# Shared-expert gate/up product for the first block moved into the last attention trip, split into halves, with output-projection, logits and exp reordering around it

A Trainium2 kernel in raw Bass, reviewed for correctness before it was run.

## The reference

~~~python
import numpy as np
import jax
import jax.numpy as jnp
def _softmax(x, axis=-1):
    return jax.nn.softmax(x, axis=axis)
def _gelu(x):
    return jax.nn.gelu(x, approximate=True)
def _silu(x):
    return jax.nn.silu(x)
def _sigmoid(x):
    return jax.nn.sigmoid(x)
def _layernorm(x, axis=-1, eps=1e-05):
    m = jnp.mean(x, axis=axis, keepdims=True)
    v = jnp.var(x, axis=axis, keepdims=True)
    return (x - m) / jnp.sqrt(v + eps)
def _scatter_add(tgt, idx, src, axis=0):
    return tgt.at[idx].add(src)
def _segment_sum(src, seg, n):
    return jax.ops.segment_sum(src, seg, n)
kernel_name = 'mk_xattn_ffn_d1_seqx_r4_265f0b'
def setup_inputs(seed: int=0):
    np.random.seed(seed)
    _w = jnp.asarray
    def _rec_inputs():
        import jax
        import jax.numpy as jnp
        _rk = jax.random.key(seed)
        x = 7.22e-05 + 1 * jax.random.normal(jax.random.fold_in(_rk, 1), (8, 112, 512), jnp.float32)
        _lenS = 112 - jax.random.randint(jax.random.fold_in(_rk, 7), (8,), 0, max(1, 112 // 4) + 1, jnp.int32)
        _lenS2 = 375 - jax.random.randint(jax.random.fold_in(_rk, 8), (8,), 0, max(1, 375 // 4) + 1, jnp.int32)
        _ctx_512P = jax.random.normal(jax.random.fold_in(_rk, 11), (8, 16, 128), jnp.float32)
        _ctx_512c = jax.random.dirichlet(jax.random.fold_in(_rk, 511), 0.3 * jnp.ones((16,), jnp.float32), (8, 375))
        _ctx_512t = jnp.einsum('bsk,bkd->bsd', _ctx_512c, _ctx_512P)
        _ctx_512t = _ctx_512t * jax.lax.rsqrt(jnp.mean(jnp.square(_ctx_512t)) + 1e-12) * 0.953939
        ctx_512 = -0.000514642 + 1.00011 * (_ctx_512t + 0.3 * jax.random.normal(jax.random.fold_in(_rk, 611), (8, 375, 128), jnp.float32))
        return (x, ctx_512)
    x, ctx_512 = _rec_inputs()
    def _L0_xattn_setup():
        import jax, jax.numpy as jnp
        import numpy as np
        B, S, H, NH, L = (2, 512, 512, 16, 128)
        HD = H // NH
        key = jax.random.key(seed)
        k1, k2, k3, k4, k5 = jax.random.split(key, 5)
        scale = 0.02
        return {'q': jax.random.normal(k1, (B, S, H), dtype=jnp.float32), 'latent_kv': jax.random.normal(k2, (B, S, L), dtype=jnp.float32), 'Wq': jax.random.normal(k3, (H, H), dtype=jnp.float32) * scale, 'Wkv_expand': jax.random.normal(k4, (2 * H, L), dtype=jnp.float32) * scale, 'Wout': jax.random.normal(k5, (H, H), dtype=jnp.float32) * scale}
    _L0_xattn_all = _L0_xattn_setup()
    _L0_xattn_in = {k: v for k, v in _L0_xattn_all.items() if k in ('Wq', 'Wkv_expand', 'Wout')}
    del _L0_xattn_all
    def _L0_ffn_setup():
        import jax, jax.numpy as jnp
        import numpy as np
        TOP_K = 2
        key = jax.random.key(seed)
        ks = jax.random.split(key, 6)
        B, S, H, F, E = (1, 512, 512, 352, 8)
        Fs = 2 * F
        std = jnp.float32(0.02)
        return {'hidden_states': jax.random.normal(ks[0], (B, S, H), jnp.float32), 'gate_weight': jax.random.normal(ks[1], (E, H), jnp.float32) * std, 'gate_up_weights': jax.random.normal(ks[2], (E, 2 * F, H), jnp.float32) * std, 'down_weights': jax.random.normal(ks[3], (E, H, F), jnp.float32) * std, 'shared_gate_up': jax.random.normal(ks[4], (2 * Fs, H), jnp.float32) * std, 'shared_down': jax.random.normal(ks[5], (H, Fs), jnp.float32) * std}
    _L0_ffn_all = _L0_ffn_setup()
    _L0_ffn_in = {k: v for k, v in _L0_ffn_all.items() if k in ('gate_weight', 'gate_up_weights', 'down_weights', 'shared_gate_up', 'shared_down')}
    del _L0_ffn_all
    return {'x': x, 'ctx_512': ctx_512, 'L0_xattn_Wq': _L0_xattn_in['Wq'], 'L0_xattn_Wkv_expand': _L0_xattn_in['Wkv_expand'], 'L0_xattn_Wout': _L0_xattn_in['Wout'], 'L0_ffn_gate_weight': _L0_ffn_in['gate_weight'], 'L0_ffn_gate_up_weights': _L0_ffn_in['gate_up_weights'], 'L0_ffn_down_weights': _L0_ffn_in['down_weights'], 'L0_ffn_shared_gate_up': _L0_ffn_in['shared_gate_up'], 'L0_ffn_shared_down': _L0_ffn_in['shared_down']}
def reference(x, ctx_512, L0_xattn_Wq, L0_xattn_Wkv_expand, L0_xattn_Wout, L0_ffn_gate_weight, L0_ffn_gate_up_weights, L0_ffn_down_weights, L0_ffn_shared_gate_up, L0_ffn_shared_down):
    import jax
    import jax.numpy as jnp
    def _L0_xattn_ref(q, latent_kv, Wq, Wkv_expand, Wout):
        import jax, jax.numpy as jnp
        import numpy as np
        B, S, H, NH, L = (2, 512, 512, 16, 128)
        HD = H // NH
        b, sq, _ = q.shape
        sk = latent_kv.shape[1]
        qp = q @ Wq.T
        kv = latent_kv @ Wkv_expand.T
        k, v = jnp.split(kv, 2, axis=-1)
        qh = qp.reshape(b, sq, NH, HD).transpose(0, 2, 1, 3)
        kh = k.reshape(b, sk, NH, HD).transpose(0, 2, 1, 3)
        vh = v.reshape(b, sk, NH, HD).transpose(0, 2, 1, 3)
        inv_sqrt_d = 1.0 / jnp.sqrt(jnp.float32(HD))
        scores = jnp.einsum('bhqd,bhkd->bhqk', qh, kh) * inv_sqrt_d
        causal = jnp.tril(jnp.ones((sq, sk), dtype=bool))
        scores = jnp.where(causal, scores, jnp.finfo(scores.dtype).min)
        attn = jax.nn.softmax(scores, axis=-1)
        out = jnp.einsum('bhqk,bhkd->bhqd', attn, vh)
        out = out.transpose(0, 2, 1, 3).reshape(b, sq, H)
        return out @ Wout.T
    def _L0_ffn_ref(hidden_states, gate_weight, gate_up_weights, down_weights, shared_gate_up, shared_down):
        import jax, jax.numpy as jnp
        import numpy as np
        TOP_K = 2
        B, S, H = hidden_states.shape
        E, twoF, _ = gate_up_weights.shape
        F = twoF // 2
        T = B * S
        x = hidden_states.reshape(T, H)
        logits = x @ gate_weight.T
        scores = jax.nn.softmax(logits, axis=-1)
        topk_w, topk_idx = jax.lax.top_k(scores, TOP_K)
        combine = jnp.zeros((T, E), x.dtype).at[jnp.arange(T)[:, None], topk_idx].add(topk_w)
        gu = jnp.einsum('th,efh->tef', x, gate_up_weights)
        act = jax.nn.silu(gu[..., :F]) * gu[..., F:]
        y = jnp.einsum('tef,te,ehf->th', act, combine, down_weights)
        Fs = shared_gate_up.shape[0] // 2
        sgu = x @ shared_gate_up.T
        sact = jax.nn.silu(sgu[:, :Fs]) * sgu[:, Fs:]
        y = y + sact @ shared_down.T
        return y.reshape(B, S, H)
    x = x + _L0_xattn_ref(_layernorm(x, axis=-1), ctx_512, L0_xattn_Wq, L0_xattn_Wkv_expand, L0_xattn_Wout)
    x = x + _L0_ffn_ref(_layernorm(x, axis=-1), L0_ffn_gate_weight, L0_ffn_gate_up_weights, L0_ffn_down_weights, L0_ffn_shared_gate_up, L0_ffn_shared_down)
    return x
_drawn_inputs = setup_inputs
def setup_inputs(seed=0):
    import zlib
    import numpy as np
    out = dict(_drawn_inputs(seed))
    spreads = {}
    factors = {'L0_xattn_Wq': 8.0,
     'L0_ffn_gate_weight': 5.505,
     'L0_ffn_gate_up_weights': 4.622,
     'L0_ffn_down_weights': 4.645,
     'L0_ffn_shared_gate_up': 3.661,
     'L0_ffn_shared_down': 3.662}
    for name, (base, spread) in spreads.items():
        noise = np.random.default_rng([zlib.crc32(name.encode()), seed]).standard_normal(out[name].shape)
        drawn = base * np.exp(spread * noise) if base else spread * noise
        out[name] = jnp.asarray(drawn.astype(out[name].dtype))
    for name, factor in factors.items():
        out[name] = (out[name] * factor).astype(out[name].dtype)
    return out
~~~

## The kernel before

This version passed the check below.

Parts that the change does not touch are left out, as marked.

~~~python
import numpy as np
import concourse.bass as bass
from concourse import mybir
from concourse.alu_op_type import AluOpType as ALU
ACT = mybir.ActivationFunctionType
F32 = mybir.dt.float32
U32 = mybir.dt.uint32
I32 = mybir.dt.int32
F32R = mybir.dt.float32r
AX = mybir.AxisListType
P = 128
LN_EPS = 1e-5
MASKED = -3.0e38
class SbufMap:
    def __init__(self, nc):
        self.nc = nc
        self.at = -(-nc.sbuf_base // 32) * 32
    def region(self, nbytes):
        start, self.at = self.at, self.at + -(-nbytes // 32) * 32
        assert self.at <= self.nc.sbuf_usable_end, self.at
        return start
    def tensor(self, name, shape, dtype=F32):
# ... lines 23 to 29 left out
def build(nc, x, ctxT, wqT, wkvT, woT, gateT, guT, dnT, sguT, sdnT, out):
    NB, SQ, H = x.shape
    L = ctxT.shape[0]
    C = H // P
    HD = 32
    NH = H // HD
    R = P // HD
    E = guT.shape[0]
    F = dnT.shape[1]
    FS = sdnT.shape[0]
    T = NB * SQ
    TOPK = 2
    NT = (TOPK * T + E * (P - 1)) // P
    FK = [(k, min(P, F - k)) for k in range(0, F, P)]
    FSK = [(k, min(P, FS - k)) for k in range(0, FS, P)]
    NJ = len(FSK)
    SCALE = float(np.float32(1.0) / np.sqrt(np.float32(HD)))
    assert L == P and NT == 21 and NB == 8 and R == 4
    m = SbufMap(nc)
    GU, DN = C * 2 * F, len(FK) * H
# ... lines 50 to 64 left out
    BLK = 4
    NBLK = NB // BLK
    W = BLK * SQ
    sh = [shared_at, shared_end]
    w_sg, w_sg2 = zip(*(loaded_and_split(sh, f"w_sg{i}", [P, C, 2 * P]) for i in range(2)))
    sg_end = sh[0]
    act_at = shared_end - 2 * 4 * 2 * H - 3 * 4 * W
    act_s, act_s2, silu_s = [None] * NBLK, [None] * NBLK, [None] * NBLK
    act0_at = small[0]
    for t, cursor in enumerate((small, [act_at, shared_end])):
# ... lines 75 to 84 left out
    ctx, ctx2 = loaded_and_split(att, "ctx", [P, NB, SQ])
    mask = m.inside(att, "mask", [SQ, C, SQ])
    xn = [m.inside(att, f"xn{i}", [SQ, H]) for i in range(2)]
    xnT = (m.inside(att, "xnT_hi", [P, C, W], F32R), m.inside(att, "xnT_lo", [P, C, W], F32R))
    qT = [m.inside(att, f"qT{i}", [P, C, W]) for i in range(NBLK)]
    kT = [m.inside(att, f"kT{i}", [P, C, W]) for i in range(NBLK)]
    v_sb = m.inside(att, "v_sb", [SQ, H])
    score_at = [sg_end, shared_end - 2 * 4 * 2 * H]
# ... lines 93 to 95 left out
    oT = tuple(nc.alloc_sbuf_tensor_at(f"oT_{part}", [P, C, SQ], F32R, offset=at)
               for part, at in (("hi", act0_at), ("lo", act0_at + 4 * W)))
    x2T = (nc.alloc_sbuf_tensor_at("x2T_hi", [P, C, T], F32R, offset=x2T_at),
           nc.alloc_sbuf_tensor_at("x2T_lo", [P, C, T], F32R, offset=wq_at))
    keep = [att[0], wq_at]
    keep_from = keep[0]
# ... lines 102 to 152 left out
    bank = [nc.alloc_psum_tensor(f"bank{i}", [P, 512], F32) for i in range(8)]
    S = bank[0:4]
    A, B, CC, D = bank[4:8]
    xs_dram = nc.dram_tensor("xs_dram", [NT * P, H], F32, kind="Internal")
    ys_dram = nc.dram_tensor("ys_dram", [NT * P, H], F32, kind="Internal")
    names = (
        "x0 xrest wq wkv wo wgate ctx wsg0 wsg1 wsd0 wsd1 we we_late "
        "const zt sel zero "
        "ctx_hi ctx_lo wkv_hi wkv_lo wq_hi wq_lo wo_hi wo_lo wg_hi wg_lo wsg_hi wsg_lo wsd_hi wsd_lo "
        "bs1 st1 rs1a rs1b xn T1 xnT_hi xnT_lo Q QT K KT V Vs "
        "S ms mask exp rr prob prob3 PT probT O oT_hi oT_lo "
        "op x1 bs2 st2 rs2a rs2b x2n T2 x2T_hi x2T_lo "
        "lgT lgs lg rt rtc lexp trip rank pos scat "
        "sg ssil sact sact_hi sact_lo sdn sres "
        "pad pad_act xin Tx xs_hi xs_lo gu_hi gu_lo dn_hi dn_hi2 dn_lo dn_lo2 eg esil eact Ta aT_hi aT_lo edn ey yst fin out").split()
    s = {n: nc.alloc_semaphore(f"s_{n}") for n in names}
    s_gat = [nc.alloc_semaphore(f"s_gat{b}") for b in range(NB)]
# ... lines 170 to 174 left out
    with nc.Block() as block:
        @block.sync
        def _(sp):
# ... lines 178 to 184 left out
            def load_sg(j):
                k, w = FSK[j]
                for n in range(2):
                    sp.dma_start(w_sg[j % 2][:, :, n * w:(n + 1) * w], sguT[:, :, n * FS + k:n * FS + k + w])\
                        .then_inc(s[f"wsg{j % 2}"], 16)
            def load_sd(j):
                k, w = FSK[j]
                sp.dma_start(w_sd[j % 2][0:w, :], sdnT[k:k + w, :]).then_inc(s[f"wsd{j % 2}"], 16)
            for j in range(2):
# ... lines 194 to 207 left out
            def next_sg(j):
                sp.wait_ge(s["sg"], NBLK * (j - 1))
                load_sg(j)
            def next_sd(j):
# ... lines 212 to 232 left out
            next_sd(5)
            sp.wait_ge(s["sg"], NBLK * NJ)
            for e in range(E - n_late, E):
                load_dn(e, s["we_late"])
# ... lines 237 to 257 left out
        def _(pool):
            cnt = [0]
            def own(ins):
                cnt[0] += 1
                ins.then_inc(s["sel"], 1)
                pool.wait_ge(s["sel"], cnt[0])
            own(pool.memset(ident[:, :], 0.0))
# ... lines 265 to 267 left out
            pool.memset(zeros[:, :], 0.0).then_inc(s["zt"], 1)
            own(pool.memset(mask[:, :, :], 0.0))
            pool.affine_select(out=mask[:, :, :], in_=mask[:, :, :], compare_op=ALU.is_ge, fill=MASKED, base=0,
                               pattern=[[0, C], [-1, SQ]], channel_multiplier=1).then_inc(s["const"], 1)
            pool.wait_ge(s["const"], 3)
# ... lines 273 to 324 left out
                    pool.wait_ge(s["edn"], len(FK) * i)
                pool.tensor_copy(dn2[0][0:w, 2, :], last).then_inc(s["dn_hi2"], 1)
                wait_alone(pool, s["dn_hi2"], i + 1)
                pool.tensor_tensor(dn2[1][0:w, 2, :], last, dn2[0][0:w, 2, :].bitcast(F32), ALU.subtract)\
                    .then_inc(s["dn_lo2"], 1)
                wait_alone(pool, s["dn_hi"], 2 * (i + 1))
                pool.tensor_tensor(dn2[1][:, 1, :], w_dn[:, bass.ds(e * DN + H, H)], dn2[0][:, 1, :].bitcast(F32),
                                   ALU.subtract).then_inc(s["dn_lo2"], 1)
            assert len(FK) == 3
            pool.wait_ge(s["pos"], 3)
            pool.wait_ge(s["we"], 16 * (3 * E - 2 * n_late))
            pool.wait_ge(s["we_late"], 16 * 2 * n_late)
            pool.wait_ge(s["sdn"], NB * NJ)
            rest = FK[-1][1]
            for t in (dn2[0], dn2[1]):
                pool.memset(t[rest:P, len(FK) - 1, :].bitcast(F32), 0.0).then_inc(s["pad"], 1)
            pool.wait_ge(s["pad"], 2)
            dn_parts(0, first=True)
            with pool.Fori(1, NT) as i:
                dn_parts(i)
            pool.wait_ge(s["yst"], 16 * NT)
            for b in range(NB):
                for k in range(TOPK):
                    pool.indirect_dma_start(
                        out=y_tok[:, b, k, :], out_offset=None, in_=ys_dram[:, :],
                        in_offset=bass.IndirectOffsetOnAxis(ap=slot_i[:, k, b:b + 1], axis=0)).then_inc(s_gat[b], 16)
        @block.tensor
        def _(pe):
            def transposes(dst, src):
                for c in range(C):
                    ins = pe.transpose(dst[:, c * SQ:(c + 1) * SQ], src[:, c * P:(c + 1) * P], ident[0:SQ, 0:SQ])
                return ins
            def product(dst, terms, start=True, stop=True):
                passes = [(a[i], b[j]) for a, b in terms for i, j in ((1, 0), (0, 1), (0, 0))]
                for n, (a, b) in enumerate(passes):
                    ins = pe.matmul(dst, a, b, start=start and n == 0, stop=stop and n == len(passes) - 1)
                return ins
            def both(pair, *at):
                return tuple(t[at] for t in pair)
            every = slice(None)
            def t1(n, bank_):
                pe.wait_ge(s["xn"], n + 1)
                transposes(bank_, xn[n % 2]).then_inc(s["T1"], 1)
            def q_proj(k, j, bank_):
                product(bank_[:, 0:W], [(both(w_q2, every, c, slice(j * P, (j + 1) * P)), both(xnT, every, c, every))
                                        for c in range(C)]).then_inc(s["Q"], 1)
            def k_proj(k, j, bank_):
                product(bank_[:, 0:W], [(both(w_kv2, every, slice(j * P, (j + 1) * P)),
                                         both(ctx2, every, slice(k * BLK, (k + 1) * BLK), every))]).then_inc(s["K"], 1)
            def v_proj(n):
                product(A[0:SQ, :], [(both(ctx2, every, n, every), both(w_kv2, every, slice(H, 2 * H)))])\
                    .then_inc(s["V"], 1)
            def out_proj(n, first, last):
                pe.wait_ge(s["oT_hi"], n + 1)
                pe.wait_ge(s["oT_lo"], n + 1)
                ins = product(D[0:SQ, :], [(both(oT, every, c, every), both(w_o2, every, c, every))
                                           for c in range(first, last)], first == 0, last == C)
                if last == C:
                    ins.then_inc(s["op"], 1)
            def t2(n):
                pe.wait_ge(s["x2n"], n + 1)
                for c in range(C):
                    ins = pe.transpose(B[:, c * SQ:(c + 1) * SQ], x2n[:, n, c * P:(c + 1) * P], ident[0:SQ, 0:SQ])
                ins.then_inc(s["T2"], 1)
            def scores(b):
                k, cols = b // BLK, slice(b % BLK * SQ, (b % BLK + 1) * SQ)
                pe.wait_ge(s["QT"], C * (k + 1))
                pe.wait_ge(s["KT"], C * (k + 1))
                for c in range(C):
                    for r in range(R):
                        rows = slice(HD * r, HD * (r + 1))
                        ins = pe.matmul(S[r][0:SQ, c * SQ:(c + 1) * SQ], qT[k][rows, c, cols], kT[k][rows, c, cols],
                                        start=True, stop=True)
                        if c == C - 1:
                            ins.then_inc(s["S"], 1)
            pe.wait_ge(s["const"], 3)
            for what in ("ctx_hi", "ctx_lo", "wkv_hi", "wkv_lo"):
                pe.wait_ge(s[what], 1)
            for j in range(C):
                k_proj(0, j, bank[4 + j])
            for n in range(BLK):
                t1(n, S[n])
            for what, value in (("wq_hi", 1), ("wq_lo", 1), ("xnT_hi", BLK), ("xnT_lo", BLK)):
                pe.wait_ge(s[what], value)
            for j in range(C):
                pe.wait_ge(s["KT"], j + 1)
                q_proj(0, j, bank[4 + j])
            scores(0)
            for n in range(BLK, NB):
                pe.wait_ge(s["QT"], n - BLK + 1)
                t1(n, bank[n])
            pe.wait_ge(s["xnT_hi"], BLK + 1)
            pe.wait_ge(s["xnT_lo"], BLK + 1)
            v_proj(0)
            pe.wait_ge(s["xnT_hi"], NB)
            pe.wait_ge(s["xnT_lo"], NB)
            def fill(j):
                q_proj(1, j, D)
                k_proj(1, j, CC)
            fill(0)
            for b in range(NB):
                if b + 1 < NB:
                    pe.wait_ge(s["mask"], R * (b + 1))
                    scores(b + 1)
                if 1 <= b + 1 < C:
                    pe.wait_ge(s["QT"], C + b + 1)
                    if b >= 2:
                        pe.wait_ge(s["x1"], b - 1)
                    pe.wait_ge(s["KT"], C + b + 1)
                    if b >= 1:
                        pe.wait_ge(s["oT_hi"], b)
                        pe.wait_ge(s["oT_lo"], b)
                    fill(b + 1)
                if b >= 2:
                    t2(b - 2)
                for r in range(R):
                    if r == 1 and b >= 1:
                        pe.wait_ge(s["QT"], C * NBLK if b >= C - 1 else C + b + 2)
                        if b >= 2:
                            pe.wait_ge(s["x1"], b - 1)
                        if b == 1:
                            pe.wait_ge(s["wo_hi"], 1)
                            pe.wait_ge(s["wo_lo"], 1)
                        out_proj(b - 1, 0, 2)
                    if r == 3 and b >= 1:
                        out_proj(b - 1, 2, 3)
                    if r < R - 1:
                        pe.wait_ge(s["prob"], (R - 1) * b + r + 1)
                    else:
                        pe.wait_ge(s["prob3"], b + 1)
                    if r == 0:
                        pe.wait_ge(s["Vs"], b + 1)
                    if r == 1 and b >= 2:
                        pe.wait_ge(s["x2T_hi"], b - 1)
                        pe.wait_ge(s["x2T_lo"], b - 1)
                    if r >= 2:
                        pe.wait_ge(s["probT"], R * b + r - 1)
                    for c in range(C):
                        ins = pe.transpose((A, B)[r % 2][0:SQ, c * SQ:(c + 1) * SQ], prob[r][:, c, :],
                                           ident[0:SQ, 0:SQ])
                    ins.then_inc(s["PT"], 1)
                if b >= 1:
                    out_proj(b - 1, 3, C)
                pe.wait_ge(s["KT"], C * NBLK if b >= C - 1 else C + b + 2)
                for h in range(NH):
                    r, c = h % R, h // R
                    if c == 0:
                        pe.wait_ge(s["probT"], R * b + r + 1)
                    ins = pe.matmul(CC[HD * r:HD * (r + 1), c * SQ:(c + 1) * SQ], v_sb[:, h * HD:(h + 1) * HD],
                                    probT[r][:, c, :], start=True, stop=True)
                ins.then_inc(s["O"], 1)
                if b + 1 < NB:
                    v_proj(b + 1)
            t2(NB - 2)
            pe.wait_ge(s["x1"], NB - 1)
            out_proj(NB - 1, 0, C)
            def shared_gu(j, t):
                k, w = FSK[j]
                n = NBLK * j + t
                dst = (S[2 * t], S[2 * t + 1])
                if t == 0:
                    pe.wait_ge(s["wsg_hi"], j + 1)
                    pe.wait_ge(s["wsg_lo"], j + 1)
                if j >= 1:
                    pe.wait_ge(s["sact"], n - NBLK + 1)
                cols = slice(t * W, (t + 1) * W)
                for f0 in range(0, 2 * w, P):
                    ins = product(dst[f0 // P][:, 0:W], [(both(w_sg2[j % 2], every, c, slice(f0, f0 + P)),
                                                          both(x2T, every, c, cols)) for c in range(C)])
                ins.then_inc(s["sg"], 1)
            out_bank = (B, CC, D, A)
            def shared_down(j, t):
                k, w = FSK[j]
                pe.wait_ge(s["wsd_hi"], j + 1)
                pe.wait_ge(s["wsd_lo"], j + 1)
                pe.wait_ge(s["sact_hi"], NBLK * j + t + 1)
                pe.wait_ge(s["sact_lo"], NBLK * j + t + 1)
                for i in range(BLK):
                    n = NB * j + t * BLK + i
                    if n >= BLK:
                        pe.wait_ge(s["sres"], n - BLK + 1)
                    if n == BLK - 1:
                        pe.wait_ge(s["rt"], 1)
                    if n == NB + BLK - 1:
                        pe.wait_ge(s["pos"], 2)
                    product(out_bank[i][0:SQ, :], [(both(act_s2[t], slice(0, w), slice(i * SQ, (i + 1) * SQ)),
                                                    both(w_sd2[j % 2], slice(0, w), every))]).then_inc(s["sdn"], 1)
            def logits(t):
                product((CC, D)[t][0:E, 0:W], [(both(w_gate2, every, c, every), both(x2T, every, c, slice(t * W, (t + 1) * W)))
                                               for c in range(C)]).then_inc(s["lgT"], 1)
            pe.wait_ge(s["mask"], R * NB)
            shared_gu(0, 0)
            pe.wait_ge(s["x2T_hi"], NB - 1)
            pe.wait_ge(s["x2T_lo"], NB - 1)
            t2(NB - 1)
            pe.wait_ge(s["oT_lo"], NB)
            pe.wait_ge(s["wg_hi"], 1)
            pe.wait_ge(s["wg_lo"], 1)
            logits(0)
            pe.wait_ge(s["x2T_hi"], NB)
            pe.wait_ge(s["x2T_lo"], NB)
            shared_gu(0, 1)
            pe.wait_ge(s["x1"], NB)
            logits(1)
            shared_gu(1, 0)
            pe.wait_ge(s["lgs"], NBLK)
            for b in range(NB):
                ins = pe.transpose(A[0:SQ, b * E:(b + 1) * E], lgT[:, b * SQ:(b + 1) * SQ], ident[0:E, 0:E])
            ins.then_inc(s["lg"], 1)
            shared_down(0, 0)
            shared_gu(1, 1)
            shared_down(0, 1)
            shared_gu(2, 0)
            pe.wait_ge(s["trip"], 1)
            pe.wait_ge(s["sres"], NB)
            pe.matmul(A[0:SQ, 0:NB * E], tri[:, :], picked[:, 0:NB, :], start=True, stop=False)
            pe.matmul(A[0:SQ, 0:NB * E], ones[:, 0:SQ], before[:, 0:NB, :], start=False, stop=True).then_inc(s["rank"], 1)
            pe.matmul(A[:, NB * E:(NB + 1) * E], ones[:, :], before[:, NB, :], start=True, stop=True)\
                .then_inc(s["rank"], 1)
            shared_down(1, 0)
            shared_gu(2, 1)
            shared_down(1, 1)
            for j in range(3, NJ):
                shared_gu(j, 0)
                shared_down(j - 1, 0)
                shared_gu(j, 1)
                shared_down(j - 1, 1)
            shared_down(NJ - 1, 0)
            shared_down(NJ - 1, 1)
            def gate_up(i):
                pe.wait_ge(s["xs_hi"], i + 1)
                pe.wait_ge(s["xs_lo"], i + 1)
                for c in range(C):
                    pe.wait_ge(s["gu_hi"], C * i + c + 1)
                    pe.wait_ge(s["gu_lo"], C * i + c + 1)
                    for n, (x_, w_) in enumerate(((0, 1), (0, 0), (1, 0))):
                        for dst, f0 in ((S[0], 0), (S[1], F)):
                            ins = pe.matmul(dst[:, 0:F], xsT[x_][:, c, :], gu2[w_][:, c, f0:f0 + F],
                                            start=c == 0 and n == 0, stop=c == C - 1 and n == 2)
                    ins.then_inc(s["eg"], 1)
            def t_x(i):
                pe.wait_ge(s["xin"], 16 * i + 16)
                for c in range(C):
                    ins = pe.transpose(S[2][:, c * P:(c + 1) * P], xs_in[:, c * P:(c + 1) * P], ident[:, :])
                ins.then_inc(s["Tx"], 1)
            def down(i):
                pe.wait_ge(s["aT_hi"], i + 1)
                pe.wait_ge(s["aT_lo"], i + 1)
                for j in range(len(FK)):
                    if j == 0:
                        pe.wait_ge(s["dn_hi"], 2 * (i + 1))
                        pe.wait_ge(s["dn_lo"], i + 1)
                    else:
                        pe.wait_ge(s["dn_lo2"], 2 * (i + 1))
                    product(A[:, :], [(both(actT_e, every, j, every), both(dn2, every, j, every))],
                            j == 0, j == len(FK) - 1).then_inc(s["edn"], 1)
            def t_act(i):
                pe.wait_ge(s["eact"], i + 1)
                for j in range(len(FK)):
                    ins = pe.transpose(S[3][:, j * P:(j + 1) * P], act_e[:, j * P:(j + 1) * P], ident[:, :])
                ins.then_inc(s["Ta"], 1)
            t_x(0)
            gate_up(0)
            t_x(1)
            pe.wait_ge(s["sres"], NB * NJ)
            pe.wait_ge(s["pad"], 2)
            pe.wait_ge(s["pad_act"], 1)
            t_act(0)
            gate_up(1)
            t_x(2)
            down(0)
            t_act(1)
            with pe.Fori(2, NT - 1) as i:
                gate_up(i)
                t_x(i + 1)
# ... lines 600 to 606 left out
            pe.wait_ge(s["ey"], NT - 1)
            down(NT - 1)
        @block.scalar
        def _(act):
            def copy_out(dst, src, sem):
                act.activation(dst, src, ACT.Copy).then_inc(s[sem], 1)
            def as_chunks(b, w=SQ, p=P):
                return b[0:p, 0:C * w].rearrange("p (c q) -> p c q", c=C)
            def hi(dst, src, sem):
                copy_out(dst, src, sem)
            def put_xnT(n, bank_):
                act.wait_ge(s["T1"], n + 1)
                at = n % BLK * SQ
                hi(xnT[0][:, :, at:at + SQ], as_chunks(bank_), "xnT_hi")
            def put_qT(k, j, bank_):
                act.wait_ge(s["Q"], C * k + j + 1)
                copy_out(qT[k][:, j, :], bank_[:, 0:W], "QT")
            def put_kT(k, j, bank_):
                act.wait_ge(s["K"], C * k + j + 1)
                copy_out(kT[k][:, j, :], bank_[:, 0:W], "KT")
            def put_v(n):
                act.wait_ge(s["V"], n + 1)
                copy_out(v_sb[:, :], A[0:SQ, :], "Vs")
            def put_x2T(n):
                act.wait_ge(s["T2"], n + 1)
                hi(x2T[0][:, :, n * SQ:(n + 1) * SQ], as_chunks(B), "x2T_hi")
            def sg_hi(j):
                act.wait_ge(s[f"wsg{j % 2}"], 32 * (j // 2 + 1))
                w2 = 2 * FSK[j][1]
                hi(w_sg2[j % 2][0][:, :, 0:w2], w_sg[j % 2][:, :, 0:w2], "wsg_hi")
            def sd_hi(j):
                act.wait_ge(s[f"wsd{j % 2}"], 16 * (j // 2 + 1))
                w = FSK[j][1]
                hi(w_sd2[j % 2][0][0:w, :], w_sd[j % 2][0:w, :], "wsd_hi")
            def exps(b, r):
                act.wait_ge(s["mask"], R * b + r + 1)
                if b >= 1:
                    act.wait_ge(s["PT"], R * (b - 1) + r + 1)
                for c in range(C):
                    ins = act.activation(prob[r][:, c, :], score[r][:, c, :], ACT.Exp, bias=negmax[:, r, c:c + 1],
                                         accum_out=rowsum[:, r, c:c + 1])
                ins.then_inc(s["exp"], 1)
            def put_pT(b, r):
                act.wait_ge(s["PT"], R * b + r + 1)
                copy_out(probT[r][:, :, :], as_chunks((A, B)[r % 2], p=SQ), "probT")
            act.wait_ge(s["ctx"], 16)
            hi(ctx2[0][:, :, :], ctx[:, :, :], "ctx_hi")
            act.wait_ge(s["wkv"], 16)
            hi(w_kv2[0][:, :], w_kv[:, :], "wkv_hi")
            for j in range(C):
                put_kT(0, j, bank[4 + j])
            act.wait_ge(s["wq"], 16)
            hi(w_q2[0][:, :, :], w_q[:, :, :], "wq_hi")
            for n in range(BLK):
                put_xnT(n, S[n])
            for j in range(C):
                put_qT(0, j, bank[4 + j])
            for n in range(BLK, NB):
                put_xnT(n, bank[n])
                exps(0, n - BLK)
            put_v(0)
            put_qT(1, 0, D)
            put_kT(1, 0, CC)
            for b in range(NB):
                if 1 <= b + 1 < C:
                    put_qT(1, b + 1, D)
                    put_kT(1, b + 1, CC)
                if b >= 2:
                    put_x2T(b - 2)
                if b < 2:
                    sg_hi(b)
                    sd_hi(b)
                if b == 2:
                    act.wait_ge(s["wgate"], 16)
                    hi(w_gate2[0][:, :, :], w_gate[:, :, :], "wg_hi")
                for r in range(0, R, 2):
                    put_pT(b, r)
                    put_pT(b, r + 1)
                    if b + 1 < NB:
                        exps(b + 1, r // 2)
                act.wait_ge(s["O"], b + 1)
                hi(oT[0][:, :, :], as_chunks(CC), "oT_hi")
                if b + 1 < NB:
                    put_v(b + 1)
                    exps(b + 1, 2)
                    exps(b + 1, 3)
            def shared_silu(j, t):
                w = FSK[j][1]
                act.wait_ge(s["sg"], NBLK * j + t + 1)
                act.activation(silu_s[t][0:w, :], S[2 * t][0:w, 0:W], ACT.Silu).then_inc(s["ssil"], 1)
            def shared_hi(j, t):
                w = FSK[j][1]
                n = NBLK * j + t
                if j >= 1:
                    act.wait_ge(s["sdn"], NB * (j - 1) + BLK * (t + 1))
                act.wait_ge(s["sact"], n + 1)
                hi(act_s2[t][0][0:w, :], act_s[t][0:w, :], "sact_hi")
            def put_logits(t):
                act.wait_ge(s["lgT"], t + 1)
                copy_out(lgT[:, t * W:(t + 1) * W], (CC, D)[t][0:E, 0:W], "lgs")
            put_x2T(NB - 2)
            shared_silu(0, 0)
            shared_hi(0, 0)
            put_x2T(NB - 1)
            put_logits(0)
            shared_silu(0, 1)
            shared_hi(0, 1)
            put_logits(1)
            sg_hi(2)
            shared_silu(1, 0)
            act.wait_ge(s["rt"], 1)
            act.activation(pexp[:, :, :], logit[:, :, :], ACT.Exp).then_inc(s["lexp"], 1)
            shared_hi(1, 0)
            shared_silu(1, 1)
            shared_hi(1, 1)
            sg_hi(3)
            sd_hi(2)
            for j in range(2, NJ):
                shared_silu(j, 0)
                shared_hi(j, 0)
                shared_silu(j, 1)
                shared_hi(j, 1)
                if j + 2 < NJ:
                    sg_hi(j + 2)
                if j + 1 < NJ:
                    sd_hi(j + 1)
            def xs_hi(i):
                act.wait_ge(s["Tx"], i + 1)
                hi(xsT[0][:, :, :], as_chunks(S[2], w=P), "xs_hi")
            def expert(i):
                return act.value_load(eid[0:1, bass.ds(i, 1)], min_val=0, max_val=E - 1)
            def gu_hi(e, i, c, first=False):
                if not first:
                    act.wait_ge(s["eg"], C * (i - 1) + c + 1)
                hi(gu2[0][:, c, :], w_gu[:, bass.ds(e * GU + c * 2 * F, 2 * F)], "gu_hi")
            def dn_hi(e, i, first=False):
                for j in range(2):
                    if not first:
                        act.wait_ge(s["edn"], len(FK) * (i - 1) + j + 1)
                    hi(dn2[0][:, j, :], w_dn[:, bass.ds(e * DN + j * H, H)], "dn_hi")
            def silu(i):
                act.wait_ge(s["eg"], C * (i + 1))
                act.activation(silu_e[:, :], S[0][:, 0:F], ACT.Silu).then_inc(s["esil"], 1)
            def put_y(i, wait=True):
                act.wait_ge(s["edn"], len(FK) * (i + 1))
                if wait:
                    act.wait_ge(s["yst"], 16 * i)
                copy_out(y_sb[:, :], A[:, :], "ey")
            def aT_hi(i):
                act.wait_ge(s["Ta"], i + 1)
                hi(actT_e[0][:, :, :], S[3][:, 0:len(FK) * P].rearrange("p (k t) -> p k t", t=P), "aT_hi")
            def step(i, first=False, second=False):
                e, e_next = expert(i), expert(i + 1)
                for c in range(C - 1):
                    gu_hi(e_next, i + 1, c)
# ... lines 762 to 785 left out
        def _(dve):
            def stats(n, bn, mv, own_sem, done):
                dve.bn_stats(bn[:, n, :], xres[:, n, :]).then_inc(s[own_sem], 1)
                dve.wait_ge(s[own_sem], n + 1)
                dve.bn_aggr(mv[:, n, :], bn[:, n, :]).then_inc(s[done], 1)
            def apply(n, dst, mv, rs, ready, done):
                dve.wait_ge(s[ready], n + 1)
                dve.tensor_scalar(dst, xres[:, n, :], mv[:, n, 0:1], rs[:, n, :],
                                  ALU.subtract, ALU.mult).then_inc(s[done], 1)
            def lo(parts, src, hi_sem, value, sem, at):
# ... lines 796 to 806 left out
            def xnT_lo(n, bank_):
                at = n % BLK * SQ
                lo(xnT, as_chunks(bank_), "xnT_hi", n + 1, "xnT_lo", (slice(None), slice(None), slice(at, at + SQ)))
            def add_attention(n):
                dve.wait_ge(s["op"], n + 1)
# ... lines 812 to 814 left out
            def apply2(n):
                apply(n, x2n[:, n, :], mv2, rstd2, "rs2b", "x2n")
            def x2T_lo(n):
                lo(x2T, as_chunks(B), "x2T_hi", n + 1, "x2T_lo", (slice(None), slice(None), slice(n * SQ, (n + 1) * SQ)))
            def sg_lo(j):
                at = (slice(None), slice(None), slice(0, 2 * FSK[j][1]))
                lo(w_sg2[j % 2], w_sg[j % 2][at], "wsg_hi", j + 1, "wsg_lo", at)
            def sd_lo(j):
                at = (slice(0, FSK[j][1]), slice(None))
                lo(w_sd2[j % 2], w_sd[j % 2][at], "wsd_hi", j + 1, "wsd_lo", at)
            def masked(b, r):
                dve.wait_ge(s["S"], R * b + r + 1)
                dve.scalar_tensor_tensor(out=score[r][:, :, :].rearrange("p c k -> p (c k)"),
                                         in0=S[r][0:SQ, 0:C * SQ], scalar=SCALE,
                                         in1=mask[:, :, :].rearrange("p c k -> p (c k)"),
                                         op0=ALU.mult, op1=ALU.add).then_inc(s["ms"], 1)
                dve.wait_ge(s["ms"], R * b + r + 1)
                dve.tensor_reduce(negmax[:, r, :], score[r][:, :, :], AX.X, ALU.max, negate=True)\
                   .then_inc(s["mask"], 1)
            def normalised(b, r):
                dve.wait_ge(s["exp"], R * b + r + 1)
# ... lines 836 to 839 left out
                dve.tensor_tensor(prob[r][:, :, :], prob[r][:, :, :],
                                  rrow[:, r, :].unsqueeze(2).to_broadcast([SQ, C, SQ]), ALU.mult)\
                   .then_inc(s["prob"], 1)
            whole = slice(None)
            dve.wait_ge(s["x0"], 16)
            stats1(0)
# ... lines 846 to 880 left out
            for b in range(NB):
                for r in range(R):
                    if b + 1 < NB:
                        masked(b + 1, r)
                    if b >= 3 and r == 0:
                        x2T_lo(b - 2)
                if b == 2:
                    x2T_lo(0)
                if b < 2:
                    sg_lo(b)
# ... lines 891 to 904 left out
            add_attention(NB - 1)
            x2T_lo(NB - 2)
            apply2(NB - 1)
            def shared_act(j, t):
                k, w = FSK[j]
                n = NBLK * j + t
                dve.wait_ge(s["ssil"], n + 1)
                if j >= 1:
                    dve.wait_ge(s["sdn"], NB * (j - 1) + BLK * (t + 1))
                up = S[2 * t + 1][0:w, 0:W] if 2 * w > P else S[2 * t][w:2 * w, 0:W]
                dve.tensor_tensor(act_s[t][0:w, :], up, silu_s[t][0:w, :], ALU.mult).then_inc(s["sact"], 1)
                lo(act_s2[t], act_s[t][0:w, :], "sact_hi", n + 1, "sact_lo", (slice(0, w), whole))
            def add_shared(j, t):
                for i in range(BLK):
# ... lines 919 to 922 left out
            cnt = [0]
            def link(ins):
                cnt[0] += 1
                ins.then_inc(s["rtc"], 1)
                dve.wait_ge(s["rtc"], cnt[0])
            def over_e(v):
# ... lines 929 to 935 left out
            shared_act(0, 0)
            x2T_lo(NB - 1)
            shared_act(0, 1)
            sg_lo(2)
# ... lines 940 to 976 left out
            link(dve.tensor_tensor(slot2[:, :, :], slot[:, :, :], oh2[:, :, :], ALU.mult))
            with nc.allow_low_precision(reason="slots are whole numbers under 2^24, exact in both types"):
                dve.tensor_reduce(slot_i[:, 0, :], slot1[:, :, :], AX.X, ALU.add).then_inc(s["pos"], 1)
                dve.tensor_reduce(slot_i[:, 1, :], slot2[:, :, :], AX.X, ALU.add).then_inc(s["pos"], 1)
# ... lines 981 to 984 left out
            for j in range(2, NJ):
                for t in range(NBLK):
                    add_shared(j - 1, t)
                    shared_act(j, t)
# ... lines 989 to 1033 left out
def kernel(x, ctx_512, L0_xattn_Wq, L0_xattn_Wkv_expand, L0_xattn_Wout, L0_ffn_gate_weight,
# ... lines 1035 to 1055 left out
    args = [nc.dram_tensor(n, a.shape, F32, kind="ExternalInput").ap() for n, a in arrays.items()]
    out = nc.dram_tensor("out", x.shape, F32, kind="ExternalOutput").ap()
# ... lines 1058 to 1061 left out
~~~

## The change

The change fills TensorE's idle time in the last attention trip. There are no next scores to compute there, so the first half of the shared-expert gate/up product for chunk 0, block 0 is issued in that slot and the second half after the attention-value matmuls. `shared_gu` gains a `halves` argument and moves above the attention loop. Output-projection pieces are merged, `logits(0)` is issued before the last `t2`, and ScalarE starts the next trip's first exponentials one transpose copy earlier.

~~~diff
--- before.py
+++ after.py
@@ -396,8 +396,23 @@
                         ins = pe.matmul(S[r][0:SQ, c * SQ:(c + 1) * SQ], qT[k][rows, c, cols], kT[k][rows, c, cols],
                                         start=True, stop=True)
                         if c == C - 1:
                             ins.then_inc(s["S"], 1)
+            def shared_gu(j, t, halves=(0, 1)):
+                k, w = FSK[j]
+                n = NBLK * j + t
+                dst = (S[2 * t], S[2 * t + 1])
+                if t == 0 and halves[0] == 0:
+                    pe.wait_ge(s["wsg_hi"], j + 1)
+                    pe.wait_ge(s["wsg_lo"], j + 1)
+                if j >= 1:
+                    pe.wait_ge(s["sact"], n - NBLK + 1)
+                cols = slice(t * W, (t + 1) * W)
+                for h in halves[0:-(-2 * w // P)]:
+                    ins = product(dst[h][:, 0:W], [(both(w_sg2[j % 2], every, c, slice(h * P, (h + 1) * P)),
+                                                    both(x2T, every, c, cols)) for c in range(C)])
+                if h == halves[-1] or w < P:
+                    ins.then_inc(s["sg"], 1)
             pe.wait_ge(s["const"], 3)
             for what in ("ctx_hi", "ctx_lo", "wkv_hi", "wkv_lo"):
                 pe.wait_ge(s[what], 1)
             for j in range(C):
@@ -425,8 +440,13 @@
             for b in range(NB):
                 if b + 1 < NB:
                     pe.wait_ge(s["mask"], R * (b + 1))
                     scores(b + 1)
+                else:
+                    pe.wait_ge(s["mask"], R * NB)
+                    pe.wait_ge(s["x2T_hi"], BLK)
+                    pe.wait_ge(s["x2T_lo"], BLK)
+                    shared_gu(0, 0, (0,))
                 if 1 <= b + 1 < C:
                     pe.wait_ge(s["QT"], C + b + 1)
                     if b >= 2:
                         pe.wait_ge(s["x1"], b - 1)
@@ -444,11 +464,9 @@
                             pe.wait_ge(s["x1"], b - 1)
                         if b == 1:
                             pe.wait_ge(s["wo_hi"], 1)
                             pe.wait_ge(s["wo_lo"], 1)
-                        out_proj(b - 1, 0, 2)
-                    if r == 3 and b >= 1:
-                        out_proj(b - 1, 2, 3)
+                        out_proj(b - 1, 0, C - 1)
                     if r < R - 1:
                         pe.wait_ge(s["prob"], (R - 1) * b + r + 1)
                     else:
                         pe.wait_ge(s["prob3"], b + 1)
@@ -463,9 +481,9 @@
                         ins = pe.transpose((A, B)[r % 2][0:SQ, c * SQ:(c + 1) * SQ], prob[r][:, c, :],
                                            ident[0:SQ, 0:SQ])
                     ins.then_inc(s["PT"], 1)
                 if b >= 1:
-                    out_proj(b - 1, 3, C)
+                    out_proj(b - 1, C - 1, C)
                 pe.wait_ge(s["KT"], C * NBLK if b >= C - 1 else C + b + 2)
                 for h in range(NH):
                     r, c = h % R, h // R
                     if c == 0:
@@ -474,25 +492,12 @@
                                     probT[r][:, c, :], start=True, stop=True)
                 ins.then_inc(s["O"], 1)
                 if b + 1 < NB:
                     v_proj(b + 1)
+            shared_gu(0, 0, (1,))
             t2(NB - 2)
             pe.wait_ge(s["x1"], NB - 1)
             out_proj(NB - 1, 0, C)
-            def shared_gu(j, t):
-                k, w = FSK[j]
-                n = NBLK * j + t
-                dst = (S[2 * t], S[2 * t + 1])
-                if t == 0:
-                    pe.wait_ge(s["wsg_hi"], j + 1)
-                    pe.wait_ge(s["wsg_lo"], j + 1)
-                if j >= 1:
-                    pe.wait_ge(s["sact"], n - NBLK + 1)
-                cols = slice(t * W, (t + 1) * W)
-                for f0 in range(0, 2 * w, P):
-                    ins = product(dst[f0 // P][:, 0:W], [(both(w_sg2[j % 2], every, c, slice(f0, f0 + P)),
-                                                          both(x2T, every, c, cols)) for c in range(C)])
-                ins.then_inc(s["sg"], 1)
             out_bank = (B, CC, D, A)
             def shared_down(j, t):
                 k, w = FSK[j]
                 pe.wait_ge(s["wsd_hi"], j + 1)
@@ -511,17 +516,15 @@
                                                     both(w_sd2[j % 2], slice(0, w), every))]).then_inc(s["sdn"], 1)
             def logits(t):
                 product((CC, D)[t][0:E, 0:W], [(both(w_gate2, every, c, every), both(x2T, every, c, slice(t * W, (t + 1) * W)))
                                                for c in range(C)]).then_inc(s["lgT"], 1)
-            pe.wait_ge(s["mask"], R * NB)
-            shared_gu(0, 0)
-            pe.wait_ge(s["x2T_hi"], NB - 1)
-            pe.wait_ge(s["x2T_lo"], NB - 1)
-            t2(NB - 1)
             pe.wait_ge(s["oT_lo"], NB)
             pe.wait_ge(s["wg_hi"], 1)
             pe.wait_ge(s["wg_lo"], 1)
             logits(0)
+            pe.wait_ge(s["x2T_hi"], NB - 1)
+            pe.wait_ge(s["x2T_lo"], NB - 1)
+            t2(NB - 1)
             pe.wait_ge(s["x2T_hi"], NB)
             pe.wait_ge(s["x2T_lo"], NB)
             shared_gu(0, 1)
             pe.wait_ge(s["x1"], NB)
@@ -678,13 +681,15 @@
                     sd_hi(b)
                 if b == 2:
                     act.wait_ge(s["wgate"], 16)
                     hi(w_gate2[0][:, :, :], w_gate[:, :, :], "wg_hi")
-                for r in range(0, R, 2):
+                put_pT(b, 0)
+                if b + 1 < NB:
+                    exps(b + 1, 0)
+                for r in range(1, R):
                     put_pT(b, r)
-                    put_pT(b, r + 1)
-                    if b + 1 < NB:
-                        exps(b + 1, r // 2)
+                if b + 1 < NB:
+                    exps(b + 1, 1)
                 act.wait_ge(s["O"], b + 1)
                 hi(oT[0][:, :, :], as_chunks(CC), "oT_hi")
                 if b + 1 < NB:
                     put_v(b + 1)
~~~

## The check

The check is the build for the chip, then a run in the instruction-level simulator with its race detector on. The run must end, and the outputs must be finite and agree with the reference within bounds. The ways it can end:

A. it passes
B. a data race: two accesses to the same memory (SBUF, PSUM or DRAM) that nothing orders, a PSUM bank conflict among them
C. a semaphore race: a wait that different increments can meet, or an increment or clear that is not ordered with a wait and can change what the wait sees
D. deadlock or hang: instructions wait on each other for ever, whether the build finds the cycle, the simulator stops, or the run times out
E. NaN or inf turns up in an output or on the way
F. wrong values: finite, but they differ from the reference by more than the check allows
G. a read of memory that was never written or still holds another tile's data, or an access out of bounds
H. the build refuses the kernel: no space, an operand or instruction that the hardware rules do not allow, or a check of the builder such as low-precision accumulation
I. the chip stops the program with an error

## The review, before the run

Sizes: NB=8, SQ=112, W=448, C=R=4, NBLK=2. FS=704 gives NJ=6 chunks, five of width 128 and one of width 64.

**Semaphore `sg` (highest risk).** ScalarE waits `act.wait_ge(s["sg"], NBLK * j + t + 1)`. SP waits `NBLK * (j - 1)`, and `NBLK * NJ` = 12 at the end. All of these assume one increment per (j, t). The new code increments under `if h == halves[-1] or w < P`.

- Default halves, w=128: the loop ends at h=1, giving one increment.
- w=64: the slice `halves[0:1]` leaves h=0, and `w < P` gives one increment.
- `shared_gu(0, 0, (0,))`: h=0 and `halves[-1]` is 0, so it increments.
- `shared_gu(0, 0, (1,))`: h=1 and `halves[-1]` is 1, so it increments again.

Block (0,0) therefore posts 2. The total is 13, and every later wait is met one product too early.

**Trace of the consequence.**
- `shared_silu(0, 0)` waits for 1 and reads S[0], which the first half wrote. DVE then reads S[1]. ScalarE has already passed `put_x2T(NB - 2)`, which needs T2 ≥ 7, and `t2(6)` follows the second half in PE order. This use is safe by accident.
- `shared_silu(0, 1)` waits for 2, which is already true before `t2(6)`. ScalarE's last real gates are `put_x2T(7)` (T2 ≥ 8) and `put_logits(0)` (lgT ≥ 1). On PE, both `logits(0)` and `t2(7)` precede `shared_gu(0, 1)`. Nothing orders the Silu read of `S[2][0:w, 0:W]` after the matmuls that write S[2].
- PE waits only for x2T_hi and x2T_lo ≥ 8 before writing S[2]. Those waits do not cover the Silu either. The read and the writes hit the same bank and quadrants unordered, which is a PSUM race. The Trainium skill's PSUM page describes the same situation as a bank collision.
- DVE's `shared_act(0, 1)` inherits the fault. It reads S[3] on `ssil` ≥ 2 with no proof that the up half exists.
- SP's `next_sg(2)` also waits for 2, so it can refill `w_sg[0]` before `shared_gu(0, 1)`. If the split's low part shares the loaded buffer (that helper is not shown), this is a second race.

S[2] was fully written earlier by `t1`, over 128 partitions and 448 columns. The stale read is therefore likely finite, not NaN or unwritten. The surplus cannot block any wait, so it causes no hang. All `sg` increments come from one in-order engine, so this is not mainly a semaphore race.

**oT aliasing.** `oT` sits at `act0_at`, where block 0's activation buffers are placed. `sg` no longer implies that `out_proj(7)` has finished reading oT.
- `act_s[0]` is written after `add_attention(7)`, which follows `op` ≥ 8 on DVE.
- The split parts follow `sact`, so they are safe too.
- `silu_s[0]` is safe only if it lies beyond the first two W-sized slots, which the left-out lines do not show.

**Checked and found safe.**
- First half in trip 7: `mask` ≥ 32 frees S[0] to S[3]. x2T ≥ 4 covers columns 0:448. wsg parts ≥ 1 come from trip 0.
- The `mask` ≥ 32 wait has the same shape as earlier trips: DVE produces `masked(7, r)` in its trip 6, so it makes no cycle.
- `out_proj(b-1, 0, C-1)` then `(C-1, C)`: start and stop are still on the first and last products, and nothing else uses D between them.
- `logits(0)` before `t2(7)`: CC is freed by oT_lo ≥ 8, and B is still guarded by x2T ≥ 7.
- ScalarE order: `exps(b+1, 0)` needs `masked(b+1, 0)`, which opens DVE's trip b, and PT ≥ 4b+1, which PE posts before it needs the next probT. The visible order shows no cycle.
- `-(-2 * w // P)` evaluates to 2 for w=128 and 1 for w=64. Operand shapes and column slices match the old loop.

The least trustworthy place is the increment condition at the end of `shared_gu` when it is called with a single half.

Chances: A 3%, B 84%, C 3%, D 2%, E 1%, F 5%, G 1%, H 1%, I 0%.

Forecast: B.

## The result

The version failed with a data race.

~~~text
RaceCondition: Single-core race (core 0)
READ(w_sg0_lo_57) without proper synchronization with prior op WRITE(w_sg0_56) that updates s_wsg0 to 48, but this READ only waited on s_wsg0 >= 32. The prior op is SDMA packets on HWDGE queue of SP (qSPDynamicHW) engines 0,1,2,3,4,5,6,7,8,9,10,11,12,13,14,15 (#16 on engine 0).
Prior Instruction I-197 :  SP DMACopy wait:S[s_sg]>=2 out=[dt.float32@w_sg0_56_set:[[1024, 128], [256, 4], [1, 128]]] in=[dt.float32@sguT_set+256:[[1408, 512], [1, 1], [1, 128]]] queue=qSPDynamicHW mode=Copy oob_is_err=True cce_op=AluOpType.bypass single_packet=False ant_dge_precooked=False  update:S[s_wsg0]+=16
Current Instruction I-1560 :  PE Matmult wait:S[s_x2T_lo]>=8 out=[dt.float32@bank2_set:[[512, 128], [1, 448]]] in=[dt.float32r@x2T_hi_113_set+448:[[3584, 128], [1, 448]], dt.float32r@w_sg0_lo_57_set:[[1024, 128], [1, 128]]] start_tensor_calc=True stop_tensor_calc=False tile_size=(128, 128) tile_position=(0, 0) 
~~~

## The repair

A later version passed the same check. Against the failing version:

~~~diff
--- before.py
+++ after.py
@@ -404,19 +404,19 @@
                 if t == 0 and halves[0] == 0:
                     pe.wait_ge(s["wsg_hi"], j + 1)
                     pe.wait_ge(s["wsg_lo"], j + 1)
                 if j >= 1:
                     pe.wait_ge(s["sact"], n - NBLK + 1)
                 cols = slice(t * W, (t + 1) * W)
                 for h in halves[0:-(-2 * w // P)]:
                     ins = product(dst[h][:, 0:W], [(both(w_sg2[j % 2], every, c, slice(h * P, (h + 1) * P)),
                                                     both(x2T, every, c, cols)) for c in range(C)])
-                if h == halves[-1] or w < P:
+                if halves[-1] == 1:
                     ins.then_inc(s["sg"], 1)
             pe.wait_ge(s["const"], 3)
             for what in ("ctx_hi", "ctx_lo", "wkv_hi", "wkv_lo"):
                 pe.wait_ge(s[what], 1)
             for j in range(C):
                 k_proj(0, j, bank[4 + j])
             for n in range(BLK):
                 t1(n, S[n])
             for what, value in (("wq_hi", 1), ("wq_lo", 1), ("xnT_hi", BLK), ("xnT_lo", BLK)):
~~~

## Why

**The fault.** The cause is the increment test at the end of the new `shared_gu`:

`if h == halves[-1] or w < P:`

`s["sg"]` has to count one completed (j, t) product per increment. The change splits product (0, 0) into two calls, and each call passes this test.

- `shared_gu(0, 0, (0,))` ends with h=0, and `halves[-1]` is 0. It increments, so `sg` is 1.
- `shared_gu(0, 0, (1,))` ends with h=1, and `halves[-1]` is 1. It increments again, so `sg` is 2.

The old code posted 1 for (0, 0). It reached 2 only on the last matmul of `shared_gu(0, 1)`.

**How the message comes about.** SP's `next_sg(j)` runs `sp.wait_ge(s["sg"], NBLK * (j - 1))` and then `load_sg(j)`. For j=2 the value is 2. It is meant to say that both blocks have finished with chunk 0's weights in `w_sg[0]`.

- The prior instruction waits `S[s_sg]>=2` and reads `sguT_set+256`. Offset 256 is k for j=2 with n=0.
- `load_sg(0)` brought `s_wsg0` to 32 with two DMAs of 16. The first DMA of `load_sg(2)` takes it to 48, as the message says.
- The current instruction writes `bank2`, which is S[2]. It reads `x2T_hi` from 448, which is W, so t=1. It is the first matmul of `shared_gu(0, 1)`: c=0, h=0, low weights times high activations.
- It reads `w_sg0_lo_57`. The tool sets this against the write to `w_sg0_56`, so the low part and the loaded buffer overlap in SBUF.
- PE knows only `s_wsg0 >= 32`, inherited through `wsg_hi` and `wsg_lo`.

In PE order the second half comes before `t2(NB - 2)`, `out_proj(NB - 1, 0, C)`, `logits(0)`, `t2(NB - 1)` and `shared_gu(0, 1)`. The refill may therefore start well before the last reader of chunk 0, and nothing orders the two.

**The repair.** The single changed line is `if halves[-1] == 1:`.

- Halves `(0,)` post nothing and halves `(1,)` post one.
- The default `(0, 1)` posts one, also for the 64-wide last chunk, where the slice leaves only h=0 but `halves[-1]` is still 1.
- The total is again 12. `sg` reaches 2 only when `shared_gu(0, 1)` completes, so the refill is ordered after its last read.

This cures the fault: the semaphore again means what its waiters assume. No wait was added and no check was relaxed. Every other line in the repair's diff is context. The moved first half, the merged `out_proj`, the earlier `logits(0)` and the earlier `exps` all remain in the passing version, so they are not at fault.

**Not settled.** The tool shows one race. The surplus also let `shared_silu(0, 1)` meet its wait for 2 before `shared_gu(0, 1)`, leaving its read of S[2] unordered against PE's writes. It could have let later refills start one product early too. These follow from the counts, but no run above shows them. How wrong the output would have been was not run.

## On a chip

Yes, the harm is real: if the refill lands before `shared_gu(0, 1)` reads, unsplit chunk 2 weights stand where chunk 0's low part should be, and the products are silently wrong. This rests on the code and on the Trainium skill's "DMA: Bandwidth & Descriptors", by which DMA engines do not wait on semaphores and any wait is made by the issuing sequencer before dispatch, and its "SBUF — State Buffer", by which engine and DMA ports are separate, so no port conflict holds the DMA back. By "PSUM — Partial Sum Buffer" the early Silu read of S[2] could also collide with PE's write; that was not run.

## The review in hindsight

The forecast was right. The deciding step was running the increment test on each of the two half calls and reaching "Block (0,0) therefore posts 2".

The tool reported one race, the one that the review put second. The review led with the Silu read of S[2] and made the refill a conditional second: "If the split's low part shares the loaded buffer (that helper is not shown), this is a second race." The refill is what the tool reported, and the message confirms the overlap. The condition was a fair one, because the layout stood in lines that are left out.

Its open doubt about `silu_s[0]` overlapping `oT` did not come true: the repaired version keeps that order of work and passes the race check.

## What to carry to other kernels

When one unit of work is split into several calls, count the increments each call posts and compare the sum with what every waiter on that semaphore assumes. A surplus increment blocks no `wait_ge`, so look for harm in buffers that are refilled or read one unit too early. Follow the count to the waiters on other engines and on the DMA queue as well as to the consumer of the result. Test an increment condition against every argument value, including the short last chunk.
